# A change to a kernel

A Trainium2 kernel in raw Bass. Each change is traced through the code before it is run; then its result is given, and at the end why.

## The inputs

From the reference program:

~~~python
kernel_name = 'mk_cond_resid_d4_seqx_r4_10edf6'
~~~

The reference program's inputs, by name, type and shape:

~~~text
x: float32 [32, 64, 512]
itok_Bx257_0_4111: int32 [32, 257]
itok_B_37_3939: int32 [32]
itok_B_0_7: int32 [32]
itok_B_0_3: int32 [32]
itok_B_0_6: int32 [32]
L0_cond_Wq: float32 [512, 512]
L0_cond_Wk: float32 [256, 512]
L0_cond_Wv: float32 [256, 512]
L0_cond_Wo: float32 [512, 512]
L0_cond_q_norm_scale: float32 [64]
L0_cond_k_norm_scale: float32 [64]
L0_cond_k_blocks: float32 [4112, 4, 16, 64]
L0_cond_v_blocks: float32 [4112, 4, 16, 64]
L1_cond_weights: float32 [8, 64, 64]
L2_cond_W_base: float32 [512, 512]
L2_cond_Wt: float32 [512, 512]
L2_cond_A: float32 [4, 16, 512]
L2_cond_B_w: float32 [4, 512, 16]
L2_cond_Wp: float32 [512, 512]
L2_cond_scaling: float32 [4]
L3_cond_W: float32 [512, 512]
L3_cond_A: float32 [8, 16, 512]
L3_cond_Bm: float32 [8, 512, 16]
L3_cond_scalings: float32 [8]
~~~

## The kernel

This version passes the check below. Parts that the changes do not touch are left out, as marked.

~~~python
import concourse.bass as bass
from concourse import mybir
from contextlib import ExitStack
import numpy as np
NB, NT, D = 32, 64, 512
G, HD = 4, 64
BLOCK, WINDOW, NSLOT = 16, 256, 257
NPOOL = 16 * NSLOT
TILES = NB // 2
C = D // 128
WS = 21
NW = 5
WX = WS + NW
WK = WS * BLOCK
CH = 3
KP = WK // CH
SP_ = KP // BLOCK
NE2, NE3, RANK = 4, 8, 16
STAGES = 3
WINDOWS = 5
NONE = 1 << 20
NEG = 1.0e30
SHIFT = 271
WIN_COLS = 32 * WS
TABLE_ROWS = NB * NSLOT + WS - WS + 4
_WIDTHS = [[("ident", 128), ("same_batch", 128), ("of3", NE3)],
           [("order", NW * NW * NB), ("off", 1), ("toff", NW * BLOCK), ("code", 1), ("ones", NB)],
           [("inv", 32), ("tpos", 1), ("win", 1)]]
CONST, NCONST = {}, [0, 0, 0]
# ... lines 30 to 35 left out
    def put(name, a):
        k, c, w = CONST[name]
        t[k][:a.shape[0], c:c + w] = a.reshape(a.shape[0], w)
# ... lines 39 to 57 left out
def after(eng, sem, value):
    if value > 0:
        eng.wait_ge(sem, value)
def build(nc, xt, xtok, kvrows, wkv, wq, wo, qs, ks, w1, wbn, wt, a2t, b2t, wpt, s2, w3, a3t, b3t, s3,
          table, kvl, subj, ad2, ad3, const, constf, conste, masks, out):
    f32, i32, f16, f32r = mybir.dt.float32, mybir.dt.int32, mybir.dt.float16, mybir.dt.float32r
    ALU, ACT, AX = mybir.AluOpType, mybir.ActivationFunctionType, mybir.AxisListType.X
    ctx = ExitStack()
    with ctx:
        def sb(name, shape, dt=f32):
            return ctx.enter_context(nc.sbuf_tensor(name, shape, dt))
        def sem(name):
            return ctx.enter_context(nc.semaphore(name))
        newkv = nc.dram_tensor("newkv", [NB * NT + 1, 2 * G * HD], f32).ap()
        newkv_t = newkv[1:NB * NT + 1, :].rearrange("(n p) f -> n p f", p=128)
        utab2 = nc.dram_tensor("utab2", [NE3 * NE2, RANK, 2, 512], f32).ap()
        utab3 = nc.dram_tensor("utab3", [NE3, RANK, 2, 512], f32).ap()
        ttab2 = nc.dram_tensor("ttab2", [NE2, 128, C, 2 * RANK], f32).ap()
        ttab3 = nc.dram_tensor("ttab3", [NE3, 128, C, 2 * RANK], f32).ap()
        wtab = nc.dram_tensor("wtab", [8, NT, NT], f32).ap()
        cst = [sb("cst", [128, NCONST[0]]), sb("cst_few", [NB, NCONST[1]]), sb("cst_first", [128, NCONST[2]])]
        def con(name, rows=128):
            k, c, w = CONST[name]
            return cst[k][0:rows, c:c + w]
        ident = con("ident")
        wq_s = [sb(f"wq_{w}", [128, C, 512], f32r) for w in ("hi", "lo")]
        wo_s = [sb(f"wo_{w}", [128, C, 512], f32r) for w in ("hi", "lo")]
        wf_s = [sb(f"wf_{w}", [128, C, 512], f32r) for w in ("hi", "lo")]
# ... lines 86 to 91 left out
        def part(rows, words, dt=f32):
            v = windows[0:rows, at[0]:at[0] + words]
            at[0] += words
            return v if dt == f32 else v.bitcast(dt)
# ... lines 96 to 132 left out
        qt_s = [sb(f"qt_s{i}", [128, 512]) for i in range(2)]
# ... lines 134 to 136 left out
        w1i = [sb(f"w1i{i}", [128, 128]) for i in range(2)]
# ... lines 138 to 150 left out
        def early(name, shape, dt=f32):
            return early_ctx.enter_context(nc.sbuf_tensor(name, shape, dt))
# ... lines 153 to 164 left out
        x1 = sb("x1", [128, 512])
        usel = [sb(f"usel{i}", [128, 2, 512], f32r) for i in range(2)]
        xo = [sb(f"xo{i}", [128, 512]) for i in range(2)]
        zh, zl = sb("zh", [128, 128], f32r), sb("zl", [128, 128], f32r)
# ... lines 169 to 172 left out
        mask = [sb(f"mask{i}", [128, WK]) for i in range(3)]
        ot_s = [sb(f"ot_{w}", [128, 4, 128], f32r) for w in ("hi", "lo")]
        xtok_s = stage[0]
        x2 = sb("x2", [128, 2, C, 128], f32r)
        x2_s = [x2[:, i] for i in range(2)]
        tsel = [sb(f"tsel{i}", [128, C, 4, 2 * RANK], f32r) for i in range(2)]
        u2p = [[x2[:, i].rearrange("p c t -> p (c t)") for i in range(2)],
               [ot_s[i][:].rearrange("p k t -> p (k t)") for i in range(2)],
               [tsel[i][:].rearrange("p c v r -> p (c v r)") for i in range(2)],
               [u2c[i].bitcast(f32r) for i in range(2)]]
        b3p = [prob[2][:].rearrange("p g k -> p (g k)")[:, 512 * i:512 * i + 512].bitcast(f32r) for i in range(2)]
        banks = ctx.enter_context(nc.psum_tensor("banks", [128, 8, 512], f32))
        bank = [banks[:, i] for i in range(8)]
        sbk = bank[0:4]
        tb = bank[4:6]
        ob = bank[6]
        gb = bank[7]
        names = """l_first l_const l_few l_kvc l_kv l_ad l_scale l_table l_wbn l_w3 l_low l_wt l_wpt l_low3 l_w1tab
            set_dve zeroed row0_stored slot_ready blk_ready blkd_ready blkrow_mm blkrow_ev covered same_ready later_ready
            lose_mm wcode_ready win_mm rows_ready idx_ready tab_ready scale_ready sin_done qtab_ready meta_ready w1_ident
            ka_mm k_sq k_vc k_ss k_ms k_rstd k_t2 k_n k_rot
            wb_ident w3_ident split_hi split_lo up_mm up_ev t2_mm t2_hi t2_ev t3_mm t3_hi t3_ev ct_mm ct_ev u2f_mm u2f_ev
            b3_scaled b3_hi b3_parts b3_stored comb_mm comb_ev u2_hi u2_parts wf_mm wf_hi wf_ev u_stored
            l_xtok xq_hi xq_lo q_mm q_sq q_ss q_ms q_rstd q_t2 q_n q_rot qt_mm qt_ev
            kt_mm kt_ev s_mm negs_ready exp_done rinv_ready norm_done pt_mm pt_ev pv_mm ot_hi ot_lo
            wo_mm x1_ready l1_mm x2_hi x2_lo z_mm z_clear z_hi z_ready out_mm xo_ready""".split()
        S = {n: sem(n) for n in names}
        l_wkv = [sem(f"l_wkv{i}") for i in range(C)]
        l_stage = [sem(f"l_stage{i}") for i in range(STAGES)]
        l_xt = [sem(f"l_xt{i}") for i in range(4)]
        l_mask = [sem(f"l_mask{i}") for i in range(3)]
        l_w1 = [sem(f"l_w1{i}") for i in range(2)]
        l_tsel = [sem(f"l_tsel{i}") for i in range(2)]
        l_usel = [sem(f"l_usel{i}") for i in range(2)]
        kv_stored = [sem(f"kv_stored{i}") for i in range(2)]
        stored = [sem(f"stored{i}") for i in range(2)]
        kv_in = [sem(f"kv_in{i}") for i in range(WINDOWS)]
        block = ctx.enter_context(nc.Block())
        splits = [(w[0][:, c], w[1][:, c], src[:, c]) for w, src in ((wq_s, wq), (wo_s, wo)) for c in range(C)]
        PAIRS = TILES // 2
        HW = WX * NB // 2
        HR = WIN_COLS // 2
        def x_count(t):
            return 1 if t == 0 else 4 + t // 4 + (1 if t % 4 else 0)
        def table_half(eng, w, a):
            lo, hi = (nscale[w][:, 32 * h:32 * h + 32].unsqueeze(1).to_broadcast([128, TILES, 32]) for h in (0, 1))
            if a == 0:
                eng.tensor_tensor(costab[w][:, :, 0:32], cosx[:], lo, ALU.mult)
                return eng.tensor_tensor(costab[w][:, :, 32:64], cosx[:], hi, ALU.mult)
            eng.tensor_tensor(sintab[w][:, :, 32:64], sinx[:], lo, ALU.mult)
            return eng.tensor_tensor(sintab[w][:, :, 0:32], nsinx[:], hi, ALU.mult)
        def qb(t):
            return gb if t == 0 else sbk[3]
        def kpair(i):
            return banks[:, 2 * (i % 3):2 * (i % 3) + 2]
        @block.sync
        def _(sp):
            sp.dma_start(wkv_s[:, 0], wkv[:, 0]).then_inc(l_wkv[0], 16)
            sp.dma_start(xt_s[0][:], xt[0]).then_inc(l_xt[0], 16)
            for c in range(1, C):
                sp.dma_start(wkv_s[:, c], wkv[:, c]).then_inc(l_wkv[c], 16)
            for i in range(1, 4):
                sp.dma_start(xt_s[i][:], xt[i]).then_inc(l_xt[i], 16)
            for w, src in (("q", qs), ("k", ks)):
                sp.dma_start(nscale[w][:], src.partition_broadcast(128)).then_inc(S["l_scale"], 16)
            def load_split(k):
                after(sp, S["split_lo"], k - STAGES + 1)
                sp.dma_start(stage[k % STAGES][:], splits[k][2]).then_inc(l_stage[k % STAGES], 16)
            def load_keys_x(i):
                for n in (2 * i + 4, 2 * i + 5):
                    sp.wait_ge(S["ka_mm"], n - 3)
                    if n == 4:
                        sp.wait_ge(S["xq_lo"], 1)
                    sp.dma_start(xt_s[n % 4][:], xt[n]).then_inc(l_xt[n % 4], 16)
            def store_pair(i):
                sp.wait_ge(S["k_rot"], i + 1)
                sp.wait_ge(S["k_vc"], i + 1)
                for a in range(2):
                    sp.dma_start(newkv_t[2 * i + a], kvo[i % 2][:, a]).then_inc(kv_stored[i % 2], 16)
            def load_rows(dst, src, name):
                for c in range(C):
                    sp.dma_start(dst[:, c], src[:, c]).then_inc(S[name], 16)
            def spread_rows():
                sp.wait_ge(S["rows_ready"], 1)
                for s in range(SP_):
                    sp.dma_start(idx_all[BLOCK * s:BLOCK * s + BLOCK].rearrange("p (k c) b -> p k c b", k=2),
                                 rows.rearrange("p k (c s b) -> p k c s b", c=CH, s=SP_)[:, :, :, s, :]).then_inc(S["idx_ready"], 16)
# ... lines 260 to 288 left out
            def load_x(t):
                if t < 4:
                    sp.wait_ge(S["ka_mm"], TILES)
                else:
                    sp.wait_ge(S["xq_lo"], t - 3)
                sp.dma_start(xt_s[t % 4][:], xt[t]).then_inc(l_xt[t % 4], 16)
            def load_mask(b):
                after(sp, S["negs_ready"], 4 * (b - 2))
                o = sp.value_load(offi[0:1, b:b + 1], min_val=0, max_val=SHIFT)
                sp.dma_start(mask[b % 3][:], masks[:, bass.ds(o, WK)]).then_inc(l_mask[b % 3], 16)
            def load_tile(t):
                i = t % 2
                after(sp, S["l1_mm"], t - 1)
                for u in range(2):
                    s = sp.value_load(subj_s[0:1, 2 * t + u:2 * t + u + 1], min_val=0, max_val=7)
                    h = slice(64 * u, 64 * u + 64)
                    sp.dma_start(w1i[i][h, h], wtab[bass.ds(s, 1)].rearrange("a c n -> (a c) n")).then_inc(l_w1[i], 16)
                after(sp, S["out_mm"], t - 1)
                if t == 0:
                    sp.wait_ge(S["wf_mm"], C)
                for u in range(2):
# ... lines 310 to 315 left out
                    for l, tab, a in ((0, utab2, a23), (1, utab3, a3)):
                        sp.dma_start(usel[i][64 * u + 32 * l:64 * u + 32 * l + 32].bitcast(f32),
                                     tab[bass.ds(a, 1)].to_broadcast([2, RANK, 2, 512])).then_inc(l_usel[i], 16)
            def store_out(t):
                sp.wait_ge(S["xo_ready"], t + 1)
                sp.dma_start(out[t], xo[t % 2][:]).then_inc(stored[t % 2], 16)
            sp.wait_ge(S["meta_ready"], 2)
            load_x(1)
# ... lines 324 to 341 left out
            def store_tables():
                for j in range(NE3 // 2):
                    sp.wait_ge(S["u2_parts"], j + 1)
                    for v in range(2):
                        sp.dma_start(utab2[8 * j:8 * j + 8, :, v], u2p[j][v].bitcast(f32)).then_inc(S["u_stored"], 16)
                sp.wait_ge(S["u_stored"], 16 * 11)
                sp.wait_ge(S["b3_stored"], 32)
            for k in range(NB):
                t = k // 2
                if k >= 1 and k + 2 < NB:
                    load_mask(k + 2)
                if k == 1:
                    store_tables()
                    load_tile(0)
                if k % 2 == 0:
                    if t >= 2:
                        store_out(t - 2)
                    if k:
                        load_tile(t)
                    if t + 4 < TILES:
                        load_x(t + 4)
                    after(sp, S["x1_ready"], t)
                    sp.dma_start(xtok_s[:], xtok[t]).then_inc(S["l_xtok"], 16)
            store_out(TILES - 2)
            store_out(TILES - 1)
            for i in range(2):
                sp.wait_ge(stored[i], 8 * TILES)
        @block.gpsimd
        def _(pool):
            P = nc.gpsimd
            P.memset(half[:], -0.5)
            P.memset(qt_s[1][:], 0.0)
            for i in range(2):
                P.memset(w1i[i][:], 0.0)
            P.memset(psum_p[0][:], 0.0).then_inc(S["zeroed"], 1)
            pool.wait_ge(S["zeroed"], 1)
            P.dma_start(newkv[0:1, :], qt_s[1][127:128]).then_inc(S["row0_stored"], 16)
            pool.wait_ge(S["slot_ready"], 1)
            for i in range(2):
                P.indirect_dma_start(blk_i[i][:], None, table, bass.IndirectOffsetOnAxis(ap=slots[:, i:i + 1], axis=0),
                                     bounds_check=NB * NSLOT + 3, oob_is_err=False).then_inc(S["l_table"], 16)
            pool.wait_ge(S["l_table"], 32)
            P.tensor_copy(blk[:, 0:WS], blk_i[0][:])
            P.tensor_copy(blk[:, WS:WX], blk_i[1][:, 0:NW]).then_inc(S["blk_ready"], 1)
            pool.wait_ge(S["blk_ready"], 1)
            pool.wait_ge(S["l_const"], 16)
            P.tensor_tensor(blkd.rearrange("p (s b) -> p s b", b=NB), blk[:].unsqueeze(2).to_broadcast([NB, WX, NB]),
                            con("ident", NB)[:, 0:NB].unsqueeze(1).to_broadcast([NB, WX, NB]), ALU.mult).then_inc(S["blkd_ready"], 1)
            def root(w, value, i):
                pool.wait_ge(S[w + "_ms"], value)
                P.tensor_tensor(rstd[i][:], ms[:], half[:], ALU.pow).then_inc(S[w + "_rstd"], 1)
            def split_low(k):
                pool.wait_ge(S["split_hi"], k + 1)
                P.tensor_tensor(splits[k][1], stage[k % STAGES][:], splits[k][0].bitcast(f32), ALU.subtract).then_inc(S["split_lo"], 1)
# ... lines 396 to 401 left out
            root("k", 3, 0)
            pool.wait_ge(S["blkrow_ev"], 2)
            for j in range(NW - 2, NW):
                last = P.tensor_scalar(same[:, j, :], blkrow, blk[:, WS + j:WS + j + 1], None, ALU.is_equal)
            last.then_inc(S["same_ready"], 1)
            split_low(0)
            root("k", 4, 0)
# ... lines 409 to 413 left out
            def gather(b, new):
                i = b % WINDOWS
                if new:
                    pool.wait_ge(kv_in[i], 96 * (b // WINDOWS) + 48)
                for c in range(CH):
                    P.indirect_dma_start(
                        kv_s[i][:, c, :], None, newkv if new else kvrows,
                        bass.IndirectOffsetOnAxis(ap=idx_all[:, new * CH + c, b:b + 1], axis=0),
                        bounds_check=NB * NT if new else NPOOL * BLOCK - 1, oob_is_err=False,
                    ).then_inc(kv_in[i], 16)
# ... lines 424 to 428 left out
            gather(1, 0)
            pool.wait_ge(S["row0_stored"], 16)
            for i in range(2):
                pool.wait_ge(kv_stored[i], 32 * (PAIRS // 2))
# ... lines 433 to 437 left out
            def root_query(t):
                root("q", t + 1, 1)
            for k in range(NB):
# ... lines 441 to 447 left out
                if k + 4 < NB:
                    pool.wait_ge(S["pv_mm"], k)
                    gather(k + 4, 0)
                if k % 2 == 0 and k // 2 + 1 < TILES:
                    root_query(k // 2 + 1)
        @block.scalar
        def _(act):
            A = nc.scalar
# ... lines 456 to 460 left out
            def xq_high(t):
                act.wait_ge(l_xt[t % 4], 16 * x_count(t))
                after(act, S["q_mm"], t)
                A.activation(xq_s[0][:], xt_s[t % 4][:], ACT.Copy).then_inc(S["xq_hi"], 1)
# ... lines 465 to 469 left out
            def key_pair(i):
                act.wait_ge(S["ka_mm"], 2 * i + 2)
                after(act, S["k_ss"], i)
                A.activation(sq[:].rearrange("p (a g) d -> p a g d", a=2),
                             kpair(i)[:, :, 0:256].rearrange("p a (g d) -> p a g d", g=G), ACT.Square).then_inc(S["k_sq"], 1)
                after(act, kv_stored[i % 2], 32 * (i // 2))
                A.activation(kvo[i % 2][:, :, 256:512], kpair(i)[:, :, 256:512], ACT.Copy).then_inc(S["k_vc"], 1)
            def split_high(k):
                act.wait_ge(l_stage[k % STAGES], 16 * (k // STAGES + 1))
                A.activation(splits[k][0], stage[k % STAGES][:], ACT.Copy).then_inc(S["split_hi"], 1)
            def evac(dst, src, ready, done, value=1):
                act.wait_ge(S[ready], value)
                A.activation(dst, src, ACT.Copy).then_inc(S[done], 1)
# ... lines 483 to 510 left out
            def keys_ev(b):
                for p in range(2):
                    act.wait_ge(S["kt_mm"], 2 * b + p + 1)
                    after(act, S["s_mm"], 4 * (b - 2) + 2 * p + 2)
                    A.activation(kt_s[b % 2][p][:], sbk[p][:, 0:WK], ACT.Copy).then_inc(S["kt_ev"], 1)
            def exps(b, g):
                act.wait_ge(S["negs_ready"], 4 * b + g + 1)
                after(act, S["norm_done"], 4 * (b - 2) + g + 1)
                pr = prob[b % 3][:, g, :]
                A.activation(pr, pr, ACT.Exp, bias=negmax[:, g:g + 1], scale=-1.0,
                             accum_out=psum_p[b % 2][:, g:g + 1]).then_inc(S["exp_done"], 1)
            def probs_ev(b, g):
                act.wait_ge(S["pt_mm"], 4 * b + g + 1)
                after(act, S["pv_mm"], b)
                A.activation(pt_s[g][:], tb[g % 2][0:KP, 0:CH * 128].rearrange("p (c q) -> p c q", c=CH),
                             ACT.Copy).then_inc(S["pt_ev"], 1)
            def attn_high(t):
                act.wait_ge(S["pv_mm"], 2 * t + 2)
                after(act, S["wo_mm"], t)
                if t == 0:
                    act.wait_ge(S["u_stored"], 16 * 11)
                A.activation(ot_s[0][:].rearrange("p k (u t) -> p u k t", u=2), ob[:].rearrange("p (u k t) -> p u k t", u=2, k=4),
                             ACT.Copy).then_inc(S["ot_hi"], 1)
            def query_square(t):
                act.wait_ge(S["q_mm"], t + 1)
                after(act, S["q_ss"], t)
                if t == 1:
                    act.wait_ge(S["k_ss"], PAIRS)
                A.activation(sq[:], qb(t)[:].rearrange("p (h d) -> p h d", h=8), ACT.Square).then_inc(S["q_sq"], 1)
            def queries_ev(t):
                act.wait_ge(S["qt_mm"], t + 1)
                after(act, S["s_mm"], 8 * (t - 1))
                A.activation(qt_s[t % 2][:], sbk[2][:], ACT.Copy).then_inc(S["qt_ev"], 1)
            def mixed_high(t):
                act.wait_ge(S["l1_mm"], t + 1)
                after(act, S["out_mm"], t)
                if t == 0:
                    act.wait_ge(S["u_stored"], 16 * 11)
                A.activation(x2_s[0], gb[:].rearrange("p (c t) -> p c t", c=C), ACT.Copy).then_inc(S["x2_hi"], 1)
            def out_ev(t):
                act.wait_ge(S["out_mm"], t + 1)
                after(act, stored[t % 2], 16 * (t // 2))
                A.activation(xo[t % 2][:], gb[:], ACT.Copy).then_inc(S["xo_ready"], 1)
            def fold_high(k):
                act.wait_ge(S["wf_mm"], k + 1)
                A.activation(wf_s[0][:, k], (gb if k else ob)[:], ACT.Copy).then_inc(S["wf_hi"], 1)
            queries_ev(0)
            evac(t3tab[:, :, :, 0].rearrange("p e c r -> p c e r"), tb[1][:].rearrange("p (c e r) -> p c e r", c=C, e=NE3), "t3_mm", "t3_hi")
            evac(ct[:], tb[0][:, 0:64], "ct_mm", "ct_ev")
            keys_ev(0)
            act.wait_ge(S["u2f_mm"], 1)
            A.activation(u2f, gb[:], ACT.Copy, scale=s2_s[:]).then_inc(S["u2f_ev"], 1)
            for g in range(G):
                exps(0, g)
# ... lines 565 to 592 left out
                        mixed_high(t - 1)
                    else:
                        fold_high(2)
                    if t + 1 < TILES:
                        queries_ev(t + 1)
                    if n < NB:
                        keys_ev(n)
                    probs_ev(k, 0)
                    probs_ev(k, 1)
                    if t == 0:
                        fold_high(3)
                    if t + 2 < TILES:
                        xq_high(t + 2)
                    probs_ev(k, 2)
                    probs_ev(k, 3)
                    if n < NB:
                        for g in range(G):
                            exps(n, g)
            attn_high(TILES - 1)
            out_ev(TILES - 2)
            mixed_high(TILES - 1)
            out_ev(TILES - 1)
        @block.vector
        def _(dve):
            V = nc.vector
            n_set = [0]
            def link(ins):
                n_set[0] += 1
                ins.then_inc(S["set_dve"], 1)
                dve.wait_ge(S["set_dve"], n_set[0])
            dve.wait_ge(S["l_kvc"], 16)
            link(V.tensor_scalar(kvc[:, 1:2], kvc[:, 0:1], 4, None, ALU.arith_shift_right))
            V.tensor_copy(kvcf[:, 1:2], kvc[:, 0:1])
            link(V.tensor_copy(kvcf[:, 0:1], kvc[:, 1:2]))
            link(V.tensor_scalar(kvcf[:, 2:3], kvcf[:, 0:1], -16.0, 0.0, ALU.add, ALU.max))
            dve.wait_ge(S["l_first"], 16)
            V.tensor_tensor(kvcf[:, 3:4], kvcf[:, 2:3], con("win", NB), ALU.add)
            link(V.tensor_tensor(kvcf[:, 4:5], kvcf[:, 0:1], con("win", NB), ALU.add))
            V.tensor_copy(slots[:], kvcf[:, 3:5]).then_inc(S["slot_ready"], 1)
            link(V.scalar_tensor_tensor(kvcf[:, 5:6], kvcf[:, 0:1], -16.0, kvcf[:, 1:2], ALU.mult, ALU.add))
            dve.wait_ge(S["l_kv"], 16)
# ... lines 634 to 641 left out
            MAGIC = 1.5 * 2.0 ** 23
# ... lines 643 to 651 left out
            link(V.scalar_tensor_tensor(turns[:], rest[:], -1.0, rest[:], ALU.mult, ALU.max))
            V.tensor_scalar(turns[:], turns[:], -1.0, float(np.pi / 2), ALU.mult, ALU.add).then_inc(S["tab_ready"], 1)
            dve.wait_ge(S["l_few"], 16)
            link(V.tensor_scalar(wt_tok[:], con("toff", NB), kvcf[:, 5:6], None, ALU.subtract))
            link(V.tensor_scalar(wt_ge[:], wt_tok[:], 0.0, None, ALU.is_ge))
            link(V.scalar_tensor_tensor(cover[:], wt_tok[:], float(NT), wt_ge[:], ALU.is_lt, ALU.mult))
            V.scalar_tensor_tensor(code[:], wt_tok[:], con("code", NB), cover[:], ALU.add, ALU.mult).then_inc(S["covered"], 1)
            dve.wait_ge(S["l_scale"], 32)
            V.tensor_scalar(nscale["q"][:], nscale["q"][:], 1.0, None, ALU.add)
            V.tensor_scalar(nscale["k"][:], nscale["k"][:], 1.0, None, ALU.add).then_inc(S["scale_ready"], 1)
            dve.wait_ge(S["scale_ready"], 1)
            dve.wait_ge(S["sin_done"], 1)
# ... lines 664 to 667 left out
            def key_pair(i):
                dve.wait_ge(S["k_sq"], i + 1)
                V.reduce_sum(ss[:], sq[:], AX).then_inc(S["k_ss"], 1)
                dve.wait_ge(S["k_ss"], i + 1)
                V.tensor_scalar(ms[:], ss[:], 1.0 / HD, 1e-6, ALU.mult, ALU.add).then_inc(S["k_ms"], 1)
                dve.wait_ge(S["k_vc"], i + 1)
                after(dve, S["k_rot"], i)
# ... lines 675 to 680 left out
                dve.wait_ge(S["k_t2"], i + 1)
                V.tensor_tensor(t1[:], t1[:], t2[:], ALU.add).then_inc(S["k_n"], 1)
                dve.wait_ge(S["k_rstd"], i + 1)
                dve.wait_ge(S["k_n"], i + 1)
# ... lines 685 to 689 left out
            def index_first():
                dve.wait_ge(S["blkrow_ev"], 2)
                for j in range(NW - 2):
                    last = V.tensor_scalar(same[:, j, :], blkrow, blk[:, WS + j:WS + j + 1], None, ALU.is_equal)
                link(last)
            def index_later():
                dve.wait_ge(S["same_ready"], 1)
                V.tensor_tensor(later, same[:, :, WIN_COLS:], con("order", NB).rearrange("p (j e) -> p j e", j=NW),
                                ALU.mult).then_inc(S["later_ready"], 1)
            def index_code():
                dve.wait_ge(S["lose_mm"], 1)
                V.scalar_tensor_tensor(wcode[:], bank[6][0:NB, 0:NW * BLOCK], 0.0, code[:], ALU.is_equal, ALU.mult).then_inc(S["wcode_ready"], 1)
            def index_rows():
                dve.wait_ge(S["win_mm"], 1)
                for i in range(2):
                    h = slice(HR * i, HR * i + HR)
                    w = bank[6 + i][0:BLOCK, 0:HR]
                    has = (qrot, qt_s[0])[i][0:BLOCK, 0:HR]
                    V.tensor_scalar(none[:, h], w, 0.0, float(NONE), ALU.is_equal, ALU.mult)
                    link(V.tensor_scalar(has, w, 0.0, float(NONE), ALU.is_gt, ALU.mult))
                    V.tensor_tensor(rows[:, 1, h], w, none[:, h], ALU.add)
                    link(V.scalar_tensor_tensor(has, blkrow[0:BLOCK, h], float(BLOCK), has, ALU.mult, ALU.add))
                    last = V.tensor_scalar(rows[:, 0, h], has, con("off", BLOCK), None, ALU.add)
                last.then_inc(S["rows_ready"], 1)
            def meta():
                link(V.tensor_scalar(w0f[:], k0f[:], -16.0, 0.0, ALU.add, ALU.max))
                link(V.scalar_tensor_tensor(w0f[:], w0f[:], 16.0, kvf[:], ALU.mult, ALU.subtract))
                V.tensor_scalar(offi[:], w0f[:], float(SHIFT), None, ALU.add).then_inc(S["meta_ready"], 1)
                dve.wait_ge(S["l_ad"], 16 * 5)
                V.tensor_copy(adf[:, 0, :], ad2_s[:])
                link(V.tensor_copy(adf[:, 1, :], ad3_s[:]))
                link(V.scalar_tensor_tensor(adf[:, 2, :], adf[:, 1, :], float(NE2), adf[:, 0, :], ALU.mult, ALU.add))
                V.tensor_copy(pair_s[:], adf[:, 2, :]).then_inc(S["meta_ready"], 1)
                dve.wait_ge(S["l_w1tab"], 16)
                V.tensor_tensor(w1tab[:], w1tab[:], con("ident", NT)[:, 0:NT].unsqueeze(1).to_broadcast([NT, 8, 64]), ALU.add).then_inc(S["w1_ident"], 1)
# ... lines 725 to 736 left out
            def low(hi, dst, src, ready, value, done):
                dve.wait_ge(S[ready], value)
                V.tensor_tensor(dst, src, hi.bitcast(f32), ALU.subtract).then_inc(S[done], 1)
            def split_low(k):
                dve.wait_ge(S["split_lo"], k)
                low(splits[k][0], splits[k][1], stage[k % STAGES][:], "split_hi", k + 1, "split_lo")
            def query_first(t):
                dve.wait_ge(S["q_sq"], t + 1)
                dve.wait_ge(S["k_rot"], min(7 + t, PAIRS))
                after(dve, S["q_rot"], t)
                src = qb(t)[:].rearrange("p (h d) -> p h d", h=8)
                cos, sin = (x["q"][:, t:t + 1, :] for x in (costab, sintab))
                V.tensor_tensor(t1[:], src, cos.to_broadcast([128, 8, 64]), ALU.mult)
                V.tensor_tensor(t2[:, :, 0:32], src[:, :, 32:64], sin[:, :, 0:32].to_broadcast([128, 8, 32]), ALU.mult)
                V.tensor_tensor(t2[:, :, 32:64], src[:, :, 0:32], sin[:, :, 32:64].to_broadcast([128, 8, 32]), ALU.mult).then_inc(S["q_t2"], 1)
            def query_sums(t):
                V.reduce_sum(ss[:], sq[:], AX).then_inc(S["q_ss"], 1)
                dve.wait_ge(S["q_ss"], t + 1)
                V.tensor_scalar(ms[:], ss[:], 1.0 / HD, 1e-6, ALU.mult, ALU.add).then_inc(S["q_ms"], 1)
                dve.wait_ge(S["q_t2"], t + 1)
                V.tensor_tensor(t1[:], t1[:], t2[:], ALU.add).then_inc(S["q_n"], 1)
            def query_last(t):
                after(dve, S["qt_mm"], t)
                dve.wait_ge(S["q_rstd"], t + 1)
                dve.wait_ge(S["q_n"], t + 1)
                V.tensor_tensor(qrot[:].rearrange("p (h d) -> p h d", h=8), t1[:],
                                rstd[1][:].unsqueeze(2).to_broadcast([128, 8, 64]), ALU.mult).then_inc(S["q_rot"], 1)
# ... lines 764 to 778 left out
            def b3_split():
                dve.wait_ge(S["b3_scaled"], 1)
                V.tensor_copy(b3p[0], b3_s[:]).then_inc(S["b3_hi"], 1)
                dve.wait_ge(S["b3_hi"], 1)
                V.tensor_tensor(b3p[1], b3_s[:], b3p[0].bitcast(f32), ALU.subtract).then_inc(S["b3_parts"], 1)
            def combined_low(j):
                if j == 3:
                    dve.wait_ge(S["u2_parts"], 2)
                low(u2p[j][0], u2p[j][1], u2c[j], "u2_hi", j + 1, "u2_parts")
            def xq_low(t):
                low(xq_s[0][:], xq_s[1][:], xt_s[t % 4][:], "xq_hi", t + 1, "xq_lo")
# ... lines 790 to 802 left out
            def soft(b, g):
                dve.wait_ge(l_mask[b % 3], 16 * (b // 3 + 1))
                if b == 2 and g == 0:
                    dve.wait_ge(S["b3_stored"], 32)
                dve.wait_ge(S["s_mm"], 4 * b + g + 1)
                after(dve, S["exp_done"], 4 * (b - 1) + g + 1)
                after(dve, S["pt_mm"], 4 * (b - 3) + g + 1)
                V.tensor_tensor_reduce(out=prob[b % 3][:, g, :], in0=sbk[g][:, 0:WK], in1=mask[b % 3][:],
                                       scale=-1.0 / 16, scalar=3.0e38, op0=ALU.add, op1=ALU.min,
                                       accum_out=negmax[:, g:g + 1]).then_inc(S["negs_ready"], 1)
            def scale(b, p):
                dve.wait_ge(S["exp_done"], 4 * b + 2 * p + 2)
                V.reciprocal(rinv[b % 2][:, 2 * p:2 * p + 2], psum_p[b % 2][:, 2 * p:2 * p + 2]).then_inc(S["rinv_ready"], 1)
                dve.wait_ge(S["rinv_ready"], 2 * b + p + 1)
                for g in (2 * p, 2 * p + 1):
                    pr = prob[b % 3][:, g, :]
                    V.tensor_scalar(pr, pr, rinv[b % 2][:, g:g + 1], None, ALU.mult).then_inc(S["norm_done"], 1)
            def attn_low(t):
                low(ot_s[0][:].rearrange("p k (u t) -> p u k t", u=2), ot_s[1][:].rearrange("p k (u t) -> p u k t", u=2),
                    ob[:].rearrange("p (u k t) -> p u k t", u=2, k=4), "ot_hi", t + 1, "ot_lo")
            def residual(t):
                dve.wait_ge(S["wo_mm"], t + 1)
                dve.wait_ge(S["l_xtok"], 16 * (t + 1))
                V.tensor_tensor(x1[:], gb[:], xtok_s[:], ALU.add).then_inc(S["x1_ready"], 1)
            def mixed_low(t):
                low(x2_s[0], x2_s[1], gb[:].rearrange("p (c t) -> p c t", c=C), "x2_hi", t + 1, "x2_lo")
            def ranks(t):
                dve.wait_ge(S["z_mm"], t + 1)
                z = sbk[3][0:64, 0:256].rearrange("p (u a t) -> p u a t", u=2, a=2)
                own = [slice(64 * u, 64 * u + 64) for u in range(2)]
                if t >= 1:
                    dve.wait_ge(S["out_mm"], t)
                for u in range(2):
                    V.tensor_copy(zh[own[u], own[u]], z[:, u, 0])
                    last = V.reduce_sum(zsum[own[u], 0:64], z[:, u].rearrange("p a t -> p t a"), AX)
                last.then_inc(S["z_hi"], 1)
                dve.wait_ge(S["z_hi"], t + 1)
                for u in range(2):
                    last = V.tensor_tensor(zl[own[u], own[u]], zsum[own[u], 0:64], zh[own[u], own[u]].bitcast(f32), ALU.subtract)
                last.then_inc(S["z_ready"], 1)
            def ranks_clear():
                dve.wait_ge(S["wf_mm"], C)
                for half in (zh, zl):
                    for u in range(2):
                        h, o = slice(64 * u, 64 * u + 64), slice(64 - 64 * u, 128 - 64 * u)
                        last = V.tensor_scalar(half[h, o], con("same_batch")[h, o], 0.0, None, ALU.mult)
                last.then_inc(S["z_clear"], 1)
            def fold_low(k):
                low(wf_s[0][:, k], wf_s[1][:, k], (gb if k else ob)[:], "wf_hi", k + 1, "wf_ev")
            def combine(j):
                dve.wait_ge(S["comb_mm"], j + 1)
                dve.wait_ge(S["u2f_ev"], 1)
                V.scalar_tensor_tensor(u2c[j], tb[j % 2][:], s2_s[:], u2f, ALU.mult, ALU.add).then_inc(S["comb_ev"], 1)
            b3_split()
            for g in range(G):
# ... lines 858 to 888 left out
                        fold_low(1)
                    for g in range(G):
                        soft(n, g)
                    if t + 1 < TILES:
                        query_last(t + 1)
                else:
                    if t == 0:
                        fold_low(2)
                        fold_low(3)
                    if t + 2 < TILES:
                        xq_low(t + 2)
                    if t >= 1:
                        ranks(t - 1)
                    if n < NB:
                        for g in range(G):
                            soft(n, g)
                    if k == 1:
                        ranks_clear()
            attn_low(TILES - 1)
            residual(TILES - 1)
            mixed_low(TILES - 1)
            ranks(TILES - 1)
        @block.tensor
        def _(pe):
            mm = nc.tensor.matmul
            def dense(to, lhs, rhs):
                for c in range(C):
                    last = mm(to, lhs(c), rhs(c), start=(c == 0), stop=(c == C - 1))
                return last
            def dense3(to, lhs, rhs, more=False):
                for c in range(C):
                    for a, b in ((0, 0), (0, 1), (1, 0)):
                        last = mm(to, lhs(a, c), rhs(b, c), start=(c == 0 and a == b), stop=(c == C - 1 and a == 1 and not more))
                return last
            def key_tile(n):
                i = n // 2
                pe.wait_ge(l_xt[n % 4], 16 * (n // 4 + 1))
                if n % 2 == 0:
                    after(pe, S["k_vc"], i - 2)
                    after(pe, S["k_t2"], i - 2)
                to = kpair(i)[:, n % 2]
                for c in range(C):
                    if n == 0:
                        pe.wait_ge(l_wkv[c], 16)
                    last = mm(to, xt_s[n % 4][:, c, :], wkv_s[:, c, :], start=(c == 0), stop=(c == C - 1))
                last.then_inc(S["ka_mm"], 1)
            def queries(t):
                pe.wait_ge(S["xq_lo"], t + 1)
                after(pe, S["negs_ready"], 8 * t - 4)
                dense3(qb(t)[:], lambda p, c: xq_s[p][:, c, :], lambda p, c: wq_s[p][:, c, :]).then_inc(S["q_mm"], 1)
            def queries_t(t):
                pe.wait_ge(S["q_rot"], t + 1)
                after(pe, S["negs_ready"], 8 * t - 1)
                o = sbk[2][:].rearrange("p (a v q t) -> p a q v t", a=2, v=2, q=2)
                for k in range(4):
                    last = nc.tensor.transpose(o[:, k // 2, k % 2], qrot[:, 128 * k:128 * k + 128], ident)
                last.then_inc(S["qt_mm"], 1)
            def index_blocks():
                pe.wait_ge(S["blkd_ready"], 1)
                pe.wait_ge(S["l_few"], 16)
                for i in range(2):
                    last = mm(bank[6 + i][0:NB, 0:HW], con("ones", NB), blkd[:, HW * i:HW * i + HW], start=True, stop=True)
                last.then_inc(S["blkrow_mm"], 1)
            def index_lose():
                pe.wait_ge(S["later_ready"], 1)
                pe.wait_ge(S["covered"], 1)
                for j in range(NW):
                    for k in range(NW):
                        last = mm(bank[6][0:NB, BLOCK * j:BLOCK * j + BLOCK], later[:, k, NB * j:NB * j + NB],
                                  cover[:, BLOCK * k:BLOCK * k + BLOCK], start=(k == 0), stop=(k == NW - 1))
                last.then_inc(S["lose_mm"], 1)
            def index_win():
                pe.wait_ge(S["wcode_ready"], 1)
                for i in range(2):
                    for j in range(NW):
                        last = mm(bank[6 + i][0:BLOCK, 0:HR], wcode[:, BLOCK * j:BLOCK * j + BLOCK], same[:, j, HR * i:HR * i + HR],
                                  start=(j == 0), stop=(j == NW - 1))
                last.then_inc(S["win_mm"], 1)
            for n in range(6):
                key_tile(n)
            index_blocks()
            for n in range(6, 10):
                key_tile(n)
            index_lose()
            for n in range(10, 12):
                key_tile(n)
            index_win()
            for n in range(12, 14):
                key_tile(n)
            pe.wait_ge(S["rows_ready"], 1)
            pe.wait_ge(S["split_lo"], C)
            queries(0)
            for n in range(14, TILES):
                key_tile(n)
            def turned(to, w, r, n):
                for k in range(C):
                    last = dense(to[:, n * k:n * k + n], lambda c: w[:, c, 128 * k:128 * k + 128], lambda c: r[:, c, :])
                return last
# ... lines 987 to 1003 left out
            pe.wait_ge(S["w3_ident"], 1)
            dense(gb[:], lambda c: upt[:, c].rearrange("p e r -> p (e r)"), lambda c: w3_s[:, c, :]).then_inc(S["u2f_mm"], 1)
            def combined(j):
                pe.wait_ge(S["ct_ev"], 2)
                pe.wait_ge(S["b3_scaled"], 1)
                pe.wait_ge(S["t3_ev"], 1)
                after(pe, S["comb_ev"], j - 1)
                mm(tb[j % 2][:], ctm[:, 2 * j:2 * j + 2, :], b3_s[:], start=True, stop=True).then_inc(S["comb_mm"], 1)
            def fold(k):
                after(pe, S["wf_ev"], k)
                if k == 1:
                    pe.wait_ge(S["u2f_ev"], 1)
                dense((gb if k else ob)[:], lambda c: wbn_s[:, c, 128 * k:128 * k + 128], lambda c: w3_s[:, c, :]).then_inc(S["wf_mm"], 1)
            def keys_t(b):
                pe.wait_ge(kv_in[b % WINDOWS], 96 * (b // WINDOWS + 1))
                after(pe, S["negs_ready"], 4 * b)
                for p in range(2):
                    for c in range(CH):
                        last = nc.tensor.transpose(sbk[p][:, KP * c:KP * c + KP], kv_s[b % WINDOWS][:, c, 128 * p:128 * p + 128],
                                                   ident[0:KP, 0:KP])
                    last.then_inc(S["kt_mm"], 1)
            def scores(b):
# ... lines 1026 to 1032 left out
                for g in range(G):
# ... lines 1034 to 1037 left out
                    cols = slice(256 * p + 128 * u, 256 * p + 128 * u + 128)
                    mm(sbk[g][:, 0:WK], qt_s[t % 2][r, cols], kt_s[b % 2][p][r, :], start=True, stop=True).then_inc(S["s_mm"], 1)
            def probs_t(b, g):
                pe.wait_ge(S["norm_done"], 4 * b + g + 1)
                after(pe, S["pt_ev"], 4 * b + g - 1)
                for c in range(CH):
                    last = nc.tensor.transpose(tb[g % 2][0:KP, 128 * c:128 * c + 128], prob[b % 3][:, g, KP * c:KP * c + KP], ident)
                last.then_inc(S["pt_mm"], 1)
            def values(b):
                t, u = b // 2, b % 2
                after(pe, S["ot_lo"], t)
                for p in range(2):
                    pe.wait_ge(S["pt_ev"], 4 * b + 2 * p + 2)
                    for c in range(CH):
                        for h in range(2):
                            g = 2 * p + h
                            col = 256 * u + 128 * p
                            last = mm(ob[64 * h:64 * h + 64, col:col + 128], kv_s[b % WINDOWS][:, c, 256 + 64 * g:320 + 64 * g],
                                      pt_s[g][:, c, :], start=(c == 0), stop=(c == CH - 1))
                last.then_inc(S["pv_mm"], 1)
            def project(t):
                pe.wait_ge(S["ot_lo"], t + 1)
                if t == 0:
                    pe.wait_ge(S["wf_ev"], C)
                after(pe, S["xo_ready"], t)
                dense3(gb[:], lambda p, c: ot_s[p][:, c, :], lambda p, c: wo_s[p][:, c, :]).then_inc(S["wo_mm"], 1)
            def mix(t):
                pe.wait_ge(S["x1_ready"], t + 1)
                pe.wait_ge(l_w1[t % 2], 32 * (t // 2 + 1))
                for c in range(C):
                    last = mm(gb[:, 128 * c:128 * c + 128], x1[:, 128 * c:128 * c + 128], w1i[t % 2][:], start=True, stop=True)
                last.then_inc(S["l1_mm"], 1)
            def base(t):
                pe.wait_ge(S["x2_lo"], t + 1)
                dense3(gb[:], lambda p, c: x2_s[p][:, c, :], lambda p, c: wf_s[p][:, c, :], more=True)
            def ranks(t, b):
                pe.wait_ge(l_tsel[t % 2], 64 * (t // 2 + 1))
                pe.wait_ge(S["x2_lo"], t + 1)
                pe.wait_ge(S["negs_ready"], 4 * b + 4)
                for u in range(2):
                    for c in range(C):
                        last = mm(sbk[3][0:64, 128 * u:128 * u + 128].rearrange("p (a t) -> p a t", a=2),
                                  tsel[t % 2][:, c, 2 * u:2 * u + 2].rearrange("p v r -> p (v r)"), x2[:, :, c, 64 * u:64 * u + 64],
                                  start=(c == 0), stop=(c == C - 1))
                last.then_inc(S["z_mm"], 1)
            def up(t):
                pe.wait_ge(S["z_ready"], t + 1)
                pe.wait_ge(S["z_clear"], 1)
                pe.wait_ge(l_usel[t % 2], 64 * (t // 2 + 1))
                for a, b in ((0, 0), (0, 1), (1, 0)):
                    last = mm(gb[:], (zh, zl)[a][:], usel[t % 2][:, b], start=False, stop=(a == 1))
                last.then_inc(S["out_mm"], 1)
            keys_t(0)
            scores(0)
# ... lines 1092 to 1120 left out
                    if t + 1 < TILES:
                        queries_t(t + 1)
                    if n < NB:
                        keys_t(n)
                    probs_t(k, 0)
                    probs_t(k, 1)
                    if t >= 1:
                        base(t - 1)
                        ranks(t - 1, k)
                    else:
                        fold(3)
                    probs_t(k, 2)
                    probs_t(k, 3)
                    if n < NB:
                        scores(n)
                    values(k)
                    if t >= 1:
                        up(t - 1)
            end = TILES - 1
            project(end)
            mix(end)
            base(end)
            ranks(end, NB - 1)
            up(end)
def kernel(x, itok_Bx257_0_4111, itok_B_37_3939, itok_B_0_7, itok_B_0_3, itok_B_0_6,
           L0_cond_Wq, L0_cond_Wk, L0_cond_Wv, L0_cond_Wo, L0_cond_q_norm_scale, L0_cond_k_norm_scale,
           L0_cond_k_blocks, L0_cond_v_blocks, L1_cond_weights, L2_cond_W_base, L2_cond_Wt, L2_cond_A,
           L2_cond_B_w, L2_cond_Wp, L2_cond_scaling, L3_cond_W, L3_cond_A, L3_cond_Bm, L3_cond_scalings):
    import concourse.bacc as bacc
    from concourse.bass_utils import run_bass_kernel_spmd
    def chunks(a):
        a = np.asarray(a)
        return np.ascontiguousarray(a.reshape(-1, 128, a.shape[1]).transpose(1, 0, 2))
    x = np.asarray(x)
    xf = x.reshape(TILES, 128, D)
    wq = np.asarray(L0_cond_Wq).T.reshape(D, 2, 2, 2, HD)
    wo = np.asarray(L0_cond_Wo).T.reshape(2, 2, 2, HD, D)
    rows = np.concatenate([np.asarray(a).transpose(0, 2, 1, 3).reshape(NPOOL * BLOCK, G * HD)
                           for a in (L0_cond_k_blocks, L0_cond_v_blocks)], axis=1)
    const, constf, conste, masks = constants()
    arrays = dict(
        xt=np.ascontiguousarray(xf.reshape(TILES, 128, C, 128).transpose(0, 3, 2, 1)),
        xtok=np.ascontiguousarray(xf),
        kvrows=rows,
        wkv=chunks(np.concatenate([np.asarray(L0_cond_Wk), np.asarray(L0_cond_Wv)], axis=0).T),
        wq=chunks(wq.transpose(0, 1, 3, 2, 4).reshape(D, 512)),
        wo=chunks(wo.transpose(0, 2, 1, 3, 4).reshape(512, D)),
        qs=np.asarray(L0_cond_q_norm_scale), ks=np.asarray(L0_cond_k_norm_scale),
        w1=np.asarray(L1_cond_weights),
        wbn=chunks(np.asarray(L2_cond_W_base)),
        wt=chunks(L2_cond_Wt),
        a2t=chunks(np.asarray(L2_cond_A).reshape(NE2 * RANK, D).T),
        b2t=chunks(np.asarray(L2_cond_B_w).transpose(1, 0, 2).reshape(D, NE2 * RANK)),
        wpt=chunks(np.asarray(L2_cond_Wp).T),
        s2=np.tile(np.repeat(np.asarray(L2_cond_scaling), RANK), 2)[:, None],
        w3=chunks(np.asarray(L3_cond_W).T),
        a3t=chunks(np.asarray(L3_cond_A).reshape(NE3 * RANK, D).T),
        b3t=np.ascontiguousarray(np.asarray(L3_cond_Bm).transpose(0, 2, 1).reshape(NE3 * RANK, D)),
        s3=np.repeat(np.asarray(L3_cond_scalings), RANK)[:, None],
        table=np.lib.stride_tricks.sliding_window_view(
            np.concatenate([np.asarray(itok_Bx257_0_4111).reshape(-1), np.zeros(WS + 3, np.int32)]), WS),
        kvl=np.asarray(itok_B_37_3939), subj=np.asarray(itok_B_0_7),
        ad2=np.asarray(itok_B_0_3), ad3=np.asarray(itok_B_0_6),
        const=const, constf=constf, conste=conste, masks=masks,
    )
    arrays = {n: np.ascontiguousarray(a) for n, a in arrays.items()}
    nc = bacc.Bacc("TRN2", target_bir_lowering=False, num_devices=1)
    args = {n: nc.dram_tensor(n + "_dram", a.shape, mybir.dt.from_np(a.dtype), kind="ExternalInput").ap()
            for n, a in arrays.items()}
    out = nc.dram_tensor("out_dram", (TILES, 128, D), mybir.dt.float32, kind="ExternalOutput").ap()
    build(nc, out=out, **args)
    r = run_bass_kernel_spmd(nc, [{n + "_dram": a for n, a in arrays.items()}], core_ids=[0])
    return r.results[0]["out_dram"].reshape(NB, NT, D)
~~~

## The check

Each version is built for the chip and then run in the instruction-level simulator with its race detector on. The run must end, and the outputs must be finite and agree with the reference within bounds. A version can fail by a data race, a semaphore race, a deadlock, NaN or inf, wrong values, a read of memory that it has not written, or a refusal by the build. The simulator fills memory that was never written with NaN and refuses most reads of bytes that still belong to an earlier tile.

## Change 1, to the kernel above

~~~diff
--- before.py
+++ after.py
@@ -188,7 +188,7 @@
         ob = bank[6]
         gb = bank[7]
         names = """l_first l_const l_few l_kvc l_kv l_ad l_scale l_table l_wbn l_w3 l_low l_wt l_wpt l_low3 l_w1tab
-            set_dve zeroed row0_stored slot_ready blk_ready blkd_ready blkrow_mm blkrow_ev covered same_ready later_ready
+            set_dve still zeroed row0_stored slot_ready blk_ready blkd_ready blkrow_mm blkrow_ev covered same_ready later_ready
             lose_mm wcode_ready win_mm rows_ready idx_ready tab_ready scale_ready sin_done qtab_ready meta_ready w1_ident
             ka_mm k_sq k_vc k_ss k_ms k_rstd k_t2 k_n k_rot
             wb_ident w3_ident split_hi split_lo up_mm up_ev t2_mm t2_hi t2_ev t3_mm t3_hi t3_ev ct_mm ct_ev u2f_mm u2f_ev
@@ -223,6 +223,13 @@
             return eng.tensor_tensor(sintab[w][:, :, 0:32], nsinx[:], hi, ALU.mult)
         def qb(t):
             return gb if t == 0 else sbk[3]
+        end = TILES - 1
+        def end_attn(h):
+            return ob[:].rearrange("p (u k t) -> p u k t", u=2, k=4)[:, :, 2 * h:2 * h + 2]
+        def end_tokens(o, h):
+            return o[:, 2 * h:2 * h + 2].rearrange("p k (u t) -> p u k t", u=2)
+        def end_mixed(h):
+            return sbk[1][:, 256 * h:256 * h + 256].rearrange("p (c t) -> p c t", c=2)
         def kpair(i):
             return banks[:, 2 * (i % 3):2 * (i % 3) + 2]
         @block.sync
@@ -363,14 +370,16 @@
                     after(sp, S["x1_ready"], t)
                     sp.dma_start(xtok_s[:], xtok[t]).then_inc(S["l_xtok"], 16)
             store_out(TILES - 2)
-            store_out(TILES - 1)
+            for h in range(2):
+                sp.wait_ge(S["xo_ready"], TILES + h)
+                sp.dma_start(out[TILES - 1][:, 256 * h:256 * h + 256], xo[1][:, 256 * h:256 * h + 256]).then_inc(stored[1], 16)
             for i in range(2):
-                sp.wait_ge(stored[i], 8 * TILES)
+                sp.wait_ge(stored[i], 8 * TILES + 16 * i)
         @block.gpsimd
         def _(pool):
             P = nc.gpsimd
+            P.memset(qt_s[1][:], 0.0).then_inc(S["still"], 1)
             P.memset(half[:], -0.5)
-            P.memset(qt_s[1][:], 0.0)
             for i in range(2):
                 P.memset(w1i[i][:], 0.0)
             P.memset(psum_p[0][:], 0.0).then_inc(S["zeroed"], 1)
@@ -608,10 +617,19 @@
                     if n < NB:
                         for g in range(G):
                             exps(n, g)
-            attn_high(TILES - 1)
-            out_ev(TILES - 2)
-            mixed_high(TILES - 1)
-            out_ev(TILES - 1)
+            act.wait_ge(S["pv_mm"], NB)
+            act.wait_ge(S["wo_mm"], end)
+            for h in range(2):
+                A.activation(end_tokens(ot_s[0], h), end_attn(h), ACT.Copy).then_inc(S["ot_hi"], 1)
+            out_ev(end - 1)
+            for h in range(2):
+                act.wait_ge(S["l1_mm"], TILES + h)
+                act.wait_ge(S["out_mm"], end)
+                A.activation(x2_s[0][:, 2 * h:2 * h + 2], end_mixed(h), ACT.Copy).then_inc(S["x2_hi"], 1)
+            for h in range(2):
+                act.wait_ge(S["out_mm"], TILES + h)
+                after(act, stored[1], 16 * (end // 2))
+                A.activation(xo[1][:, 256 * h:256 * h + 256], sbk[2][:, 256 * h:256 * h + 256], ACT.Copy).then_inc(S["xo_ready"], 1)
         @block.vector
         def _(dve):
             V = nc.vector
@@ -904,10 +922,16 @@
                             soft(n, g)
                     if k == 1:
                         ranks_clear()
-            attn_low(TILES - 1)
-            residual(TILES - 1)
-            mixed_low(TILES - 1)
-            ranks(TILES - 1)
+            for h in range(2):
+                low(end_tokens(ot_s[0], h), end_tokens(ot_s[1], h), end_attn(h), "ot_hi", TILES + h, "ot_lo")
+            for h in range(2):
+                dve.wait_ge(S["wo_mm"], TILES + h)
+                dve.wait_ge(S["l_xtok"], 16 * TILES)
+                cols = slice(256 * h, 256 * h + 256)
+                V.tensor_tensor(x1[:, cols], sbk[0][:, cols], xtok_s[:, cols], ALU.add).then_inc(S["x1_ready"], 1)
+            for h in range(2):
+                low(x2_s[0][:, 2 * h:2 * h + 2], x2_s[1][:, 2 * h:2 * h + 2], end_mixed(h), "x2_hi", TILES + h, "x2_lo")
+            ranks(end)
         @block.tensor
         def _(pe):
             mm = nc.tensor.matmul
@@ -964,6 +988,11 @@
                         last = mm(bank[6 + i][0:BLOCK, 0:HR], wcode[:, BLOCK * j:BLOCK * j + BLOCK], same[:, j, HR * i:HR * i + HR],
                                   start=(j == 0), stop=(j == NW - 1))
                 last.then_inc(S["win_mm"], 1)
+            def run_in():
+                pe.wait_ge(S["still"], 1)
+                for n in range(2):
+                    mm(gb[:], qt_s[1][:, 0:128], qt_s[1][:], start=True, stop=True)
+            run_in()
             for n in range(6):
                 key_tile(n)
             index_blocks()
@@ -1136,12 +1165,42 @@
                     values(k)
                     if t >= 1:
                         up(t - 1)
-            end = TILES - 1
-            project(end)
-            mix(end)
-            base(end)
+            def project_end():
+                pe.wait_ge(S["negs_ready"], 4 * NB)
+                for h in range(2):
+                    cols = slice(256 * h, 256 * h + 256)
+                    for c in range(C):
+                        pe.wait_ge(S["ot_lo"], TILES + c // 2)
+                        for a, b in ((0, 0), (0, 1), (1, 0)):
+                            last = mm(sbk[0][:, cols], ot_s[a][:, c, :], wo_s[b][:, c, cols], start=(c == 0 and a == b), stop=(c == C - 1 and a == 1))
+                    last.then_inc(S["wo_mm"], 1)
+            def mix_end():
+                pe.wait_ge(l_w1[end % 2], 32 * (end // 2 + 1))
+                for h in range(2):
+                    pe.wait_ge(S["x1_ready"], TILES + h)
+                    for c in (2 * h, 2 * h + 1):
+                        last = mm(sbk[1][:, 128 * c:128 * c + 128], x1[:, 128 * c:128 * c + 128], w1i[end % 2][:], start=True, stop=True)
+                    last.then_inc(S["l1_mm"], 1)
+            def base_end(h):
+                pe.wait_ge(S["x2_lo"], TILES + h)
+                for c in (2 * h, 2 * h + 1):
+                    for a, b in ((0, 0), (0, 1), (1, 0)):
+                        mm(sbk[2][:], x2_s[a][:, c, :], wf_s[b][:, c, :], start=(c == 0 and a == b), stop=False)
+            def up_end():
+                pe.wait_ge(S["z_ready"], TILES)
+                pe.wait_ge(l_usel[end % 2], 64 * (end // 2 + 1))
+                for h in range(2):
+                    cols = slice(256 * h, 256 * h + 256)
+                    for a, b in ((0, 0), (0, 1), (1, 0)):
+                        last = mm(sbk[2][:, cols], (zh, zl)[a][:], usel[end % 2][:, b, cols], start=False, stop=(a == 1))
+                    last.then_inc(S["out_mm"], 1)
+            project_end()
+            mix_end()
+            base_end(0)
+            pe.wait_ge(S["x2_lo"], TILES + 1)
             ranks(end, NB - 1)
-            up(end)
+            base_end(1)
+            up_end()
 def kernel(x, itok_Bx257_0_4111, itok_B_37_3939, itok_B_0_7, itok_B_0_3, itok_B_0_6,
            L0_cond_Wq, L0_cond_Wk, L0_cond_Wv, L0_cond_Wo, L0_cond_q_norm_scale, L0_cond_k_norm_scale,
            L0_cond_k_blocks, L0_cond_v_blocks, L1_cond_weights, L2_cond_W_base, L2_cond_Wt, L2_cond_A,
~~~

### Trace

1. Hunks in order.
- Names: adds semaphore `still`.
- Helpers: `end` = 15; `end_attn(h)` views `ob` (bank 6), `end_tokens` views `ot_s`, `end_mixed(h)` views `sbk[1]` columns 256h..256h+255.
- Sync: last store split in two halves on `xo_ready` 16, 17; final `stored` waits changed.
- GpSimd: the `qt_s[1]` memset moves first and increments `still`.
- ScalarE tail: half copies from `ob`, `sbk[1]`, `sbk[2]`; `ot_hi`, `x2_hi`, `xo_ready`.
- VectorE tail: half `low` and residual from `ob`, `sbk[0]`, `sbk[1]`; `ot_lo`, `x1_ready`, `x2_lo`.
- TensorE head: `run_in` writes `gb` (bank 7) from `qt_s[1]`.
- TensorE tail: `project_end` into bank 0, `mix_end` bank 1, `base_end` and `up_end` bank 2.

2. Counts. Tiles 0..14 leave `ot_hi`, `ot_lo`, `wo_mm`, `x1_ready`, `l1_mm`, `x2_hi`, `x2_lo`, `xo_ready`, `out_mm` at 15. The halves make 16 and 17, matching `TILES + h`. `ranks(end, ..)` has its own wait `x2_lo` 16, but the added `pe.wait_ge(S["x2_lo"], TILES + 1)` covers all four chunks of `x2`. `z_mm` and `z_ready` reach 16. No wait is unreachable.

3. `stored`. `stored[0]`: tiles 0, 2, .., 14 give 8×16 = 128 = `8 * TILES`. `stored[1]`: tiles 1..13 give 112, the halves 32, total 144 = 128 + 16. ScalarE's wait `16 * (end // 2)` = 112 is met by the seven old stores alone, since the half stores wait on `xo_ready` 16, raised after that wait. The two half DMAs share `stored[1]`, and only the full 144 is waited on. This closes.

4. `run_in`. Does it read `qt_s[1]` unwritten? `pe.wait_ge(S["still"], 1)` follows the memset over all `[128, 512]`. Shapes: stationary 128×128, moving 128×512, output one bank, fp32 as in `mix`. The later writers of `qt_s[1]` (`queries_ev(1)`) wait `qt_mm`, raised by later TensorE work. Later users of bank 7 (`index_blocks` writes, VectorE reads after `win_mm`) follow through TensorE semaphores; matmuls complete in program order, as the Trainium skill, "PSUM — Partial Sum Buffer", states. The DMA from `qt_s[1][127:128]` waits `zeroed`, still the last memset, and now `qt_s[1]` is written even earlier. `half` remains ahead of `zeroed`.

5. Removed waits. `project` had `after(pe, S["xo_ready"], t)` and guarded `gb`; the tail no longer writes `gb`. `up` had `z_clear`, already waited in `up(0)`. `attn_high`'s `pv_mm` 32 and `wo_mm` 15 are kept. `values(31)` waits `ot_lo` 15, unchanged. Banks 0..2: last readers are `soft(31, g)`, covered by `negs_ready` 128 in `project_end`, and `keys_ev(31)`, `queries_ev(15)`, whose outputs `scores(31)` consumes; its waits are partly left out. `x1` half 0 is rewritten after `wo_mm` 16, which lies behind `mix(14)` on TensorE. No fault from removal.

6. Bank 6, `ob`. ScalarE issues, with no wait between them:
`A.activation(end_tokens(ot_s[0], h), end_attn(h), ACT.Copy).then_inc(S["ot_hi"], 1)` for h = 0, 1.
VectorE's h = 0 `low` waits `ot_hi` 16 only and reads `end_attn(0)`. At that moment ScalarE starts h = 1, reading `ob` columns 128..255 and 384..511 on all 128 partitions, while VectorE reads columns 0..127 and 256..383 of the same bank. Does anything order the two? VectorE waits for h = 0; ScalarE h = 1 waits for nothing from VectorE. In the old code `attn_low` waited for the one whole-bank copy. The Trainium skill, "PSUM — Partial Sum Buffer", states that two different engines on one bank and quadrant collide even for read against read and at disjoint columns, and that guarding is by bank, not address. This pair is unordered on every schedule.

7. Bank 0. `project_end` h = 0 writes `sbk[0][:, 0:256]` in 12 matmuls and raises `wo_mm` 16. VectorE then runs `V.tensor_tensor(x1[:, cols], sbk[0][:, cols], ...)` on columns 0..255. TensorE goes straight to h = 1; its waits `ot_lo` 16 and 17 are already met, and it writes columns 256..511 of bank 0 with no wait on `x1_ready` 16. A TensorE write overlaps a VectorE read in one bank, all four quadrants. The data itself survives the `start=True` of h = 1, which clears bits only, after group 0 has finished; the conflict is the bank access.

8. Bank 1. `mix_end` h = 0 writes columns 0..255, raises `l1_mm` 16; ScalarE reads `end_mixed(0)` after `l1_mm` 16 and `out_mm` 15. TensorE h = 1 waits `x1_ready` 17 only, and writes columns 256..511. VectorE's `low` for h = 0 waits `x2_hi` 16 and reads the bank while TensorE's h = 1 write and ScalarE's h = 1 read are unordered against it. Three engines share the bank without guards.

9. Bank 2 values. `base_end(0)`: c = 0, (0,0) has `start=True` over all 512 columns, setting every bit; the other five add. `ranks` uses `sbk[3]`, a different bank, so its start does not clear bank 2. `base_end(1)`: c = 2, 3, `start` False, adds. `up_end` adds per half. The sum equals the old `dense3` plus `up`. `ranks` writing bank 3 waits `negs_ready` 128 and VectorE reads it after `z_mm` 16. The arithmetic holds.

10. Bank 2 access. `up_end` h = 0 raises `out_mm` 16; ScalarE copies `sbk[2][:, 0:256]` while TensorE's h = 1 matmuls write 256..511 with no wait on `xo_ready` 16. Same kind of conflict as step 7. In addition the `base_end` group, opened over the whole bank, has its stop in `up_end` h = 0 on columns 0..255, before h = 1 adds to columns 256..511. `xo[1]` halves and their stores touch disjoint columns in SBUF, ordered by `xo_ready` 16 and 17.

11. Views. `end_attn(h)`: `ob` as p u k t with u = 2, k = 4, t = 64, sliced to k = 2h, 2h+1: shape [128, 2, 2, 64]. `end_tokens`: `ot_s[:, 2h:2h+2]` is [128, 2, 128], to p u k t [128, 2, 2, 64]. They agree. A correction to step 6: with t = 64, h = 0 reads columns 0..127 and 256..383, as given, so it stands. `project_end` chunk c waits `ot_lo` 16 + c // 2, the half that holds chunk c. `end_mixed` is [128, 2, 128], matching `x2_s[0][:, 2h:2h+2]`. Each VectorE operation has one PSUM input. No SBUF or PSUM space is added.

12. Weighing. Counts, shapes and the warm-up close. Byte-level ordering is sound throughout: every read of a half waits for that half's writer. There are four same-bank pairs of different engines with no semaphore between them, in banks 6, 0, 1 and 2, absent from the old code where each bank was finished whole before the next engine touched it. The first met is ScalarE's h = 1 read against VectorE's h = 0 read of `ob`; if read pairs are not counted, TensorE's write to bank 0 against VectorE's read follows at once. The check counts a PSUM bank conflict as a data race, so the forecast is a failure of that kind.

Verdict before the run: it fails with a data race (chance of passing: 14 in 100).

### Result

The version failed with a data race.

~~~text
PsumBankConflict: PSUM bank conflict (core 0): DVE READ(banks) and the earlier Activation READ(banks) both use PSUM bank 6, partitions 0-31, and nothing orders them: the earlier instruction is Activation instruction #467 and engine DVE is only synchronized with Activation instructions through #466.
Prior Instruction I-4598 : ACT Activation out=[dt.float32r@ot_hi_set+256:[[512, 128], [64, 2], [128, 2], [1, 64]]] in=[dt.float32@banks_set+3200:[[4096, 128], [256, 2], [1, 128]], 0, 1, 0] func=ActivationFunctionType.Copy  update:S[ot_hi]++1
Current Instruction I-6355 : DVE TensorTensor wait:S[ot_hi]>=16 out=[dt.float32r@ot_lo_set:[[512, 128], [64, 2], [128, 2], [1, 64]]] in=[dt.float32@banks_set+3072:[[4096, 128], [256, 2], [1, 128]], dt.float32@ot_hi_set:[[512, 128], [64, 2], [128, 2], [1, 64]]] op=AluOpType.subtract  update:S[ot_lo]++1
~~~

## Trying a fix

Step 6 found this: DVE's `low` waits `ot_hi` >= 16 and reads bank 6 from 3072, while Activation #467, half 1, reads from 3200; only #466 is ordered. Steps 7, 8 and 10 name the siblings. Bank 6 needs a wait for 17, the others a bank per half.

~~~diff
--- before.py
+++ after.py
@@ -230,5 +230,9 @@
             return o[:, 2 * h:2 * h + 2].rearrange("p k (u t) -> p u k t", u=2)
         def end_mixed(h):
-            return sbk[1][:, 256 * h:256 * h + 256].rearrange("p (c t) -> p c t", c=2)
+            return (sbk[1], tb[1])[h][:, 256 * h:256 * h + 256].rearrange("p (c t) -> p c t", c=2)
+        def end_proj(h):
+            return (sbk[0], tb[0])[h][:, 256 * h:256 * h + 256]
+        def end_out(h):
+            return (sbk[2], ob)[h][:, 256 * h:256 * h + 256]
         def kpair(i):
             return banks[:, 2 * (i % 3):2 * (i % 3) + 2]
@@ -630,5 +634,5 @@
                 act.wait_ge(S["out_mm"], TILES + h)
                 after(act, stored[1], 16 * (end // 2))
-                A.activation(xo[1][:, 256 * h:256 * h + 256], sbk[2][:, 256 * h:256 * h + 256], ACT.Copy).then_inc(S["xo_ready"], 1)
+                A.activation(xo[1][:, 256 * h:256 * h + 256], end_out(h), ACT.Copy).then_inc(S["xo_ready"], 1)
         @block.vector
         def _(dve):
@@ -924,10 +928,10 @@
                         ranks_clear()
             for h in range(2):
-                low(end_tokens(ot_s[0], h), end_tokens(ot_s[1], h), end_attn(h), "ot_hi", TILES + h, "ot_lo")
+                low(end_tokens(ot_s[0], h), end_tokens(ot_s[1], h), end_attn(h), "ot_hi", TILES + 1, "ot_lo")
             for h in range(2):
                 dve.wait_ge(S["wo_mm"], TILES + h)
                 dve.wait_ge(S["l_xtok"], 16 * TILES)
                 cols = slice(256 * h, 256 * h + 256)
-                V.tensor_tensor(x1[:, cols], sbk[0][:, cols], xtok_s[:, cols], ALU.add).then_inc(S["x1_ready"], 1)
+                V.tensor_tensor(x1[:, cols], end_proj(h), xtok_s[:, cols], ALU.add).then_inc(S["x1_ready"], 1)
             for h in range(2):
                 low(x2_s[0][:, 2 * h:2 * h + 2], x2_s[1][:, 2 * h:2 * h + 2], end_mixed(h), "x2_hi", TILES + h, "x2_lo")
@@ -1173,5 +1177,5 @@
                         pe.wait_ge(S["ot_lo"], TILES + c // 2)
                         for a, b in ((0, 0), (0, 1), (1, 0)):
-                            last = mm(sbk[0][:, cols], ot_s[a][:, c, :], wo_s[b][:, c, cols], start=(c == 0 and a == b), stop=(c == C - 1 and a == 1))
+                            last = mm(end_proj(h), ot_s[a][:, c, :], wo_s[b][:, c, cols], start=(c == 0 and a == b), stop=(c == C - 1 and a == 1))
                     last.then_inc(S["wo_mm"], 1)
             def mix_end():
@@ -1180,11 +1184,12 @@
                     pe.wait_ge(S["x1_ready"], TILES + h)
                     for c in (2 * h, 2 * h + 1):
-                        last = mm(sbk[1][:, 128 * c:128 * c + 128], x1[:, 128 * c:128 * c + 128], w1i[end % 2][:], start=True, stop=True)
+                        last = mm((sbk[1], tb[1])[h][:, 128 * c:128 * c + 128], x1[:, 128 * c:128 * c + 128], w1i[end % 2][:], start=True, stop=True)
                     last.then_inc(S["l1_mm"], 1)
             def base_end(h):
                 pe.wait_ge(S["x2_lo"], TILES + h)
                 for c in (2 * h, 2 * h + 1):
-                    for a, b in ((0, 0), (0, 1), (1, 0)):
-                        mm(sbk[2][:], x2_s[a][:, c, :], wf_s[b][:, c, :], start=(c == 0 and a == b), stop=False)
+                    for o in range(2):
+                        for a, b in ((0, 0), (0, 1), (1, 0)):
+                            mm(end_out(o), x2_s[a][:, c, :], wf_s[b][:, c, 256 * o:256 * o + 256], start=(c == 0 and a == b), stop=False)
             def up_end():
                 pe.wait_ge(S["z_ready"], TILES)
@@ -1193,5 +1198,5 @@
                     cols = slice(256 * h, 256 * h + 256)
                     for a, b in ((0, 0), (0, 1), (1, 0)):
-                        last = mm(sbk[2][:, cols], (zh, zl)[a][:], usel[end % 2][:, b, cols], start=False, stop=(a == 1))
+                        last = mm(end_out(h), (zh, zl)[a][:], usel[end % 2][:, b, cols], start=False, stop=(a == 1))
                     last.then_inc(S["out_mm"], 1)
             project_end()
~~~

Later halves move to banks 4, 5 and 6. `values(31)` has waited `pt_ev` 128, which frees banks 4 and 5, and `ot_lo` 17 frees bank 6 before `base_end`. Each output bank opens once with `start=True`, and no count changes. The added risk is an old reader of a reused bank, or an SBUF race hidden behind the first message; the printed waits leave neither in sight. Chance of passing: 85 in 100.

The patched version passed the check.

The run confirms the patch, though not on a chip, and it cures the fault. The pass covers all eight edits together; those for banks 0, 1 and 2 were never run alone. The split of `ob` stays, but the overlap of VectorE's first `low` with ScalarE's second copy is given up. `base_end` now issues twice as many matmuls, each half as wide.

## Why change 1 failed

The Trainium skill, "PSUM — Partial Sum Buffer", gives the rule: two different engines on one bank and quadrant must be ordered, read against read and disjoint columns included. Before the change, `attn_low` waited for the single whole-bank copy in `attn_high`, so ScalarE had finished with bank 6. A chip would be harmed wherever the two reads overlap in time: that page reports status 1004 and mostly wrong data for colliding readers.

The trace in hindsight. Step 6 decided it: it named the exact pair in bank 6. Step 12's "four same-bank pairs" counts banks, not pairs: bank 1 alone holds three (step 8), six in all. The message settles step 12's doubt, "if read pairs are not counted": they are counted. The conflicts of steps 7, 8 and 10 were not reached; the patched version has none of them, since each second half has its own bank. Step 10's remark on the stop flag is not settled: the patched version reads `end_out(0)` only after the stop of a group that covers just those columns, so it does not test the case. Step 5 rested on the left-out waits of `scores`, and step 2's counts of 15 on left-out loop lines.

To carry over. When a PSUM result is split into column halves so that engines overlap, check each half's bank: a wait on the first half leaves the consumer unordered against another engine's access to the second half of the same bank and quadrant, even when both only read. Give each half its own bank, or order each such pair: the consumer waits for the other engine's access to the bank, or that engine waits for the consumer before it touches the bank again.
